# A change to a kernel

A Trainium2 kernel in raw Bass. Each change is traced through the code before it is run; then its result is given, and at the end why.

## The inputs

From the reference program:

~~~python
kernel_name = 'mk_adj_preln_d4_adj_r2_cf9ea5'
~~~

The reference program's inputs, by name, type and shape:

~~~text
x: float32 [8, 2048, 64]
adj: float32 [8, 2048, 2048]
L0_gnn_U: float32 [2048, 16]
L0_gnn_w_scale: float32 []
L1_gnn_W: float32 [64, 64]
L1_gnn_a: float32 [128, 1]
L2_gnn_W1: float32 [64, 64]
L2_gnn_b1: float32 [64]
L2_gnn_W2: float32 [64, 64]
L2_gnn_b2: float32 [64]
L2_gnn_W_ih: float32 [192, 64]
L2_gnn_b_ih: float32 [192]
L2_gnn_W_hh: float32 [192, 64]
L2_gnn_b_hh: float32 [192]
L3_gnn_gamma: float32 [64]
L3_gnn_beta: float32 [64]
L3_gnn_W: float32 [64, 64]
L3_gnn_b: float32 [64]
~~~

## The kernel

This version passes the check below. Parts that the changes do not touch are left out, as marked.

~~~python
from contextlib import ExitStack
import concourse.bass as bass
from concourse import mybir
ALU = mybir.AluOpType
ACT = mybir.ActivationFunctionType
AX = mybir.AxisListType.X
F32 = mybir.dt.float32
F16 = mybir.dt.float16
BF16 = mybir.dt.bfloat16
I32 = mybir.dt.int32
P = 128
CB = 4
MAT_SCALE = 1024.0
# ... lines 14 to 20 stand in the diff
RSQRT_STEPS = 11
LN_STEPS = 6 + RSQRT_STEPS
U_SCALE = 16.0
class Chain:
    def __init__(self, eng, sem, base):
        self.eng, self.sem, self.base, self.n = eng, sem, base, 0
    def do(self, ins):
        ins.then_inc(self.sem, 1)
        self.n += 1
    def settle(self, back=0):
        self.eng.wait_ge(self.sem, self.base + (self.n - back))
    def link(self, ins):
        self.do(ins)
        self.settle()
# ... lines 35 to 39 left out
        ch.link(eng.scalar_tensor_tensor(out=t, in0=y, scalar=-0.5, in1=y, op0=ALU.mult, op1=ALU.mult))
        ch.link(eng.tensor_tensor(t, t, x, ALU.mult))
        ch.link(eng.scalar_tensor_tensor(out=y, in0=t, scalar=1.5, in1=y, op0=ALU.add, op1=ALU.mult))
def gnn_kernel(nc, x, adj, U, w_scale, L1W, L1a, W1, b1, W2, b2, W_ih, b_ih, W_hh, b_hh,
               gamma, beta, L3W, L3b, out, xs, vs):
    B, N, C = x.shape
    R = U.shape[1]
    NB = N // P
    NQ = NB // CB
    D = C + 1
    UK = 3 * R
    chunks = [(n, k) for n in range(NB) for k in range(n // CB + 1)]
    NCH = len(chunks)
    first_chunk = [chunks.index((n, 0)) for n in range(NB)]
    off_diag = [min(CB, n - CB * k) for n, k in chunks]
    up_index = [sum(1 for c in off_diag[:i] if c > 0) for i in range(NCH)]
    NUP = sum(1 for c in off_diag if c > 0)
    TCH = NB * NQ
# ... lines 58 to 62 left out
    with ctx:
        def sb(name, shape, dt):
            return ctx.enter_context(nc.sbuf_tensor(name, shape, dt))
        def sem(name):
            return ctx.enter_context(nc.semaphore(name))
        mat = sb("mat", [P, NB, NB, 2, P], F16)
        rows = sb("rows", [P, 2, N], F32)
        cols = sb("cols", [P, 2, NB, P], F32)
        s1row = cols[:, 0, :, :].rearrange("p i c -> p (i c)")
        m1T = s1row
# ... lines 73 to 75 left out
        cat = sb("cat", [P, NB, 2 * C + 1], F32)
        h = cat[:, :, C:2 * C]
        h1 = cat[:, :, C:2 * C + 1]
        xt = sb("xt", [P, NB, C], F32)
        vec = sb("vec", [P, NB, 2 * D], F16)
        vec_d = sb("vec_d", [P, NB, 2 * D], F16)
        u_st = vec_d[:, :, :].rearrange("p i c -> p (i c)")[0:UK, 0:N]
        vout = vec_d[:, :, :].bitcast(F32)
        tmp = sb("tmp", [P, NB, D], F32)
        scr = sb("scr", [P, 6 * 512], F32)
        a_sum_b = scr[:, 0:1024].rearrange("p (s n) -> p s n", s=2)
# ... lines 87 to 93 stand in the diff
        t_w = scr[:, 1024:1280].rearrange("p (i c) -> p i c", i=CB)
        msum = scr[:, 1280:1280 + CB * D].rearrange("p (i c) -> p i c", i=CB)
        catT = scr[:, 1600:1600 + CB * P]
        yred = sb("yred", [P, 2, 8 * D], F32)
# ... lines 98 to 100 left out
        yq = sb("yq", [P, CB, C], F32)
        rsum = sb("rsum", [P, NB, NQ], F32)
# ... lines 103 to 109 stand in the diff
        ident16 = sb("ident16", [P, P], F16)
        zeros16 = sb("zeros16", [P, P], F16)
        ones16 = sb("ones16", [P, P], F16)
        onesf = sb("onesf", [P, P], F32)
        wa = sb("wa", [C, C + 2], F32)
        wa1 = sb("wa1", [C, P], F32)
        w1s = sb("w1s", [C, C], F32)
        w2s = sb("w2s", [C, C], F32)
        b1s = sb("b1s", [C, 1], F32)
        b2s = sb("b2s", [P, C], F32)
        wcat = sb("wcat", [P, 4 * C], F32)
        bias2 = sb("bias2", [C, 4 * C], F16)
        bn_sum = sb("bn_sum", [P, 2, C], F32)
        bn_part = yred[:, 1, 0:2 * C].rearrange("p (t c) -> p t c", t=2)
        bnv = sb("bnv", [C, 8], F32)
        gb = sb("gb", [C, 2], F32)
# ... lines 126 to 139 left out
        fin_v = [vec[:, :, :].bitcast(F32), vout]
        fin_x = [xt[:, :, :], tmp[:, :, 0:C]]
# ... lines 142 to 144 left out
        t_elu = scr[:, 2816:2816 + CB * C].rearrange("p (i c) -> p i c", c=C)
        tp = ctx.enter_context(nc.psum_tensor("tp", [P, 2, 512], F32))
        acc = [ctx.enter_context(nc.psum_tensor(f"acc{i}", [P, 3, 512], F32)) for i in range(2)]
        s_ps = acc[0][:, 0:2, :]
        y_ps = acc[0][:, 2, :]
        deg_ps = acc[1][:, 2, 0:NB]
        k_ps = [acc[1][:, i, :].bitcast(F16) for i in range(2)]
        wh_ps = acc[0][:, 0:2, :].rearrange("p a (i c) -> p (a i) c", c=C)
        s12_ps = acc[0][:, 2, 0:2 * NB].rearrange("p (i t) -> p i t", t=2)
        m_ps = acc[1][:, 1:3, :].rearrange("p a (i c) -> p (a i) c", c=C)
        gate_ps = [acc[i][:, 2, :].rearrange("p (i c) -> p i c", c=4 * C) for i in range(2)]
        w_in, set_pe, set_dve, set_pool = (sem(n) for n in ("w_in", "set_pe", "set_dve", "set_pool"))
        row_in = [sem(f"row_in{i}") for i in range(2)]
        col_in = [sem(f"col_in{i}") for i in range(2)]
        arow_in = [sem(f"arow_in{i}") for i in range(2)]
        x0_in, xr_in, x1_out, x1_in = (sem(n) for n in ("x0_in", "xr_in", "x1_out", "x1_in"))
        x3_out, v3_out = sem("x3_out"), sem("v3_out")
        w3_in, e_set = sem("w3_in"), sem("e_set")
        fin_in = [sem(f"fin_in{i}") for i in range(2)]
        fin_out = [sem(f"fin_out{i}") for i in range(2)]
        at_done, slog_done, sig_done, asum_done, kf_done, khi_done, klo_done, kup_t, kup_done = (
            sem(n) for n in ("at_done", "slog_done", "sig_done", "asum_done", "kf_done", "khi_done",
                             "klo_done", "kup_t", "kup_done"))
        deg_done, deg_read, dh_done, v0_hi, v0_done, y_done, y_read, x1_done = (
            sem(n) for n in ("deg_done", "deg_read", "dh_done", "v0_hi", "v0_done", "y_done", "y_read", "x1_done"))
        ln0_step, h0_ready, deg_step, y_step, v_step, f_step = (
            sem(n) for n in ("ln0_step", "h0_ready", "deg_step", "y_step", "v_step", "f_step"))
# ... lines 172 to 179 stand in the diff
            "msg_in", "msg_done", "cat_t", "cat_cp", "gate_mm", "rz_done", "pre_done", "n_done", "gru_done"))
        x3_ready, m3_in, v3_done = sem("x3_ready"), sem("m3_in"), sem("v3_done")
        f_mm, f_vt, f_vtcp, f_out, f_relu, f_y, f_add = (sem(n) for n in (
# ... lines 183 to 192 stand in the diff
            sp.dma_start(tmp[:, :, 0:R], U.rearrange("(i p) r -> p i r", p=P)).then_inc(w_in, 16)
            sp.dma_start(wsc[:, :], w_scale.partition_broadcast(P)).then_inc(w_in, 16)
# ... lines 195 to 210 left out
            def load_step(b, n, first):
                s = n % 2
                if not (first and n < 2):
                    back = first_chunk[n - 1] if n >= 2 else first_chunk[NB - 1] - NCH if n == 0 else 0
                    sp.wait_ge(asum_done, b * NCH + back)
# ... lines 216 to 220 left out
            def load_residual(b):
                sp.dma_start(xt[:, :, :], xv[b]).then_inc(xr_in, 16)
            def store_x1(b):
                sp.wait_ge(x1_done, b * NQ + NQ)
                sp.dma_start(xs[b], xt[:, :, :]).then_inc(x1_out, 16)
# ... lines 226 to 237 left out
            def load_row(b, i, first):
                s = i % 2
                if first and i < 2:
                    sp.wait_ge(asum_done, B * NCH)
                else:
                    sp.wait_ge(a2t_done, b * TCH + NQ * (i - 1))
                sp.dma_start(rows[:, s, :], adj_rows[b, i]).then_inc(arow_in[s], 16)
            def store_x3(b):
                sp.wait_ge(x3_ready, b + 1)
                sp.dma_start(xs[b], xt[:, :, :]).then_inc(x3_out, 16)
# ... lines 248 to 253 left out
            sp.dma_start(xt[:, :, :], xs[0]).then_inc(x1_in, 16)
            with sp.Fori(0, B - 1) as b:
# ... lines 256 to 259 left out
                sp.dma_start(xt[:, :, :], xs[b + 1]).then_inc(x1_in, 16)
# ... lines 261 to 267 left out
            sp.wait_ge(x3_out, B * 16)
            sp.wait_ge(v3_out, B * 16)
# ... lines 270 to 286 left out
            for s in range(2):
                sp.wait_ge(fin_out[s], 16 * (B // 2))
# ... lines 289 to 295 left out
        def _(pe):
# ... lines 297 to 305 left out
            for o in range(2):
                for i in range(NB):
                    ins = pe.transpose(acc[o][0:UK, i // 8, :].bitcast(F16)[:, (i % 8) * P:(i % 8 + 1) * P],
# ... lines 309 to 311 left out
            def k_step(b, n, late):
                for k in range(n // CB + 1):
# ... lines 314 to 319 left out
                    if not known(b, ck - 1):
                        pe.wait_ge(asum_done, b * NCH + (ck - 1))
                        pe.wait_ge(sig_done, b * NCH + (ck - 1))
                    for m in range(m0, m1):
                        src = cols[:, n % 2, m, :] if m < n else rows[:, n % 2, n * P:(n + 1) * P]
                        ins = pe.transpose(tp[:, ck % 2, (m - m0) * P:(m - m0 + 1) * P], src, ident[:, :])
                    ins.then_inc(at_done, 1)
# ... lines 327 to 333 stand in the diff
                off, u = off_diag[ck], up_index[ck]
                if off <= 0:
                    return
                pe.wait_ge(klo_done, b * NCH + (ck + 1))
# ... lines 338 to 344 left out
                for m in range(CB * k, CB * k + off):
                    for part in range(2):
                        pe.matmul(deg_ps[:, m:m + 1], mat[:, n, m, part, :], ones16[:, 0:1],
                                  start=False, stop=False, skip_group_check=True)
                        c = (m - CB * k) * 2 + part
                        ins = pe.transpose(k_ps[u % 2][:, c * P:(c + 1) * P], mat[:, n, m, part, :], ident16[:, :])
                ins.then_inc(kup_t, 1)
            def finish_k(b, late):
                while late:
# ... lines 354 to 372 stand in the diff
                k_step(0, n, late)
            finish_k(0, late)
            with pe.Fori(1, B) as b:
                for n in range(NB):
# ... lines 377 to 383 stand in the diff
                    if c >= 2:
                        pe.wait_ge(alo_done, b * TCH + (c - 1))
                    for j in range(CB):
# ... lines 387 to 400 stand in the diff
                pe.matmul(tp[:, c, 0:1], zeros16[:, :], ones16[:, 0:1], start=True, stop=True)
# ... lines 402 to 412 left out
            def layer1(b):
# ... lines 414 to 419 left out
                for c in range(NQ):
                    dst = acc[1][:, c, :] if c < 3 else tp[:, 0, :]
# ... lines 422 to 429 left out
                pe.wait_ge(b_ready, b + 1)
                for q in range(NQ):
                    a = acc[q % 2]
                    if q >= 2:
                        pe.wait_ge(acc_read, b * (3 * NQ) + (q - 1))
                    for bank in range(3):
                        pe.matmul(a[:, bank, 0:3 * 2 * D], zeros16[:, :],
                                  vec[:, 0:3, :].rearrange("p i c -> p (i c)"),
# ... lines 438 to 446 stand in the diff
                        ins.then_inc(g_used, 1)
                    pe.matmul(a[:, 2, 2 * 2 * D:3 * 2 * D], zeros16[:, :], vec[:, 0, :], start=False, stop=True,
                              skip_group_check=True).then_inc(acc_done, 1)
            def layer2(b):
                h_transposed(b, 2)
                for c in range(NQ):
                    dst = acc[0][0:C, c, :] if c < 3 else acc[1][0:C, 0, :]
# ... lines 454 to 460 left out
                for q in range(NQ):
# ... lines 462 to 477 stand in the diff
                for i in range(CB):
                    g = gate_ps[i // 2][:, i % 2, :]
                    pe.matmul(g, catT[:, i * P:(i + 1) * P], wcat[:, :], start=True, stop=False)
                    ins = pe.matmul(g, ones16[0:C, :], bias2[:, :], start=False, stop=True)
# ... lines 482 to 496 stand in the diff
                layer3(b, True)
            layer1(B - 1)
            layer2(B - 1)
            layer3(B - 1, False)
# ... lines 501 to 509 left out
            with pe.Fori(0, B // 2) as t:
                for s in range(2):
                    pe.wait_ge(fin_in[s], t * 32 + 32)
                    for q in range(NQ):
# ... lines 514 to 522 left out
                        for i in range(CB):
                            ins = pe.matmul(acc[c % 2][:, 0, i * C:(i + 1) * C], fin_vt[c % 2][0:D, i * P:(i + 1) * P],
# ... lines 525 to 528 left out
        def _(act):
            def k_sig(b, ck):
                w = (min(CB, chunks[ck][0] + 1 - CB * chunks[ck][1])) * P
                act.wait_ge(slog_done, b * NCH + (ck + 1))
                if not known(b, ck - 1):
                    act.wait_ge(kf_done, b * NCH + (ck - 1))
                act.activation(s_sig_b[:, ck % 2, 0:w], s_ps[:, ck % 2, 0:w], ACT.Sigmoid,
                               scale=1.0 / (U_SCALE * U_SCALE)).then_inc(sig_done, 1)
            def k_hi(b, ck):
                n, k = chunks[ck]
                m0, m1 = CB * k, min(CB * k + CB, n + 1)
                act.wait_ge(kf_done, b * NCH + (ck + 1))
                act.activation(mat[:, n, m0:m1, 0, :],
                               k_f32_b[:, ck % 2, 0:(m1 - m0) * P].rearrange("p (i c) -> p i c", c=P),
                               ACT.Copy).then_inc(khi_done, 1)
            def k_up(b, ck):
                n, k = chunks[ck]
                off, u = off_diag[ck], up_index[ck]
                if off <= 0:
                    return
                act.wait_ge(kup_t, b * NUP + (u + 1))
                act.activation(mat[:, CB * k:CB * k + off, n, :, :],
# ... lines 551 to 563 stand in the diff
            with act.Fori(1, B) as b:
                k_batch(b)
            def a_hi(b, c):
                i, k = c // NQ, c % NQ
                act.wait_ge(a2t_done, b * TCH + (c + 1))
                act.activation(mat[:, CB * k:CB * k + CB, i, 0, :],
                               tp[:, c % 2, :].rearrange("p (j c) -> p j c", c=P), ACT.Copy,
                               scale=MAT_SCALE).then_inc(ahi_done, 1)
            for c in range(TCH):
# ... lines 573 to 577 left out
            def layer1(b):
                h_copy(b, 1)
                for c in range(NQ):
                    act.wait_ge(s1_mm, b * NQ + (c + 1))
                    src = acc[1][:, c, :] if c < 3 else tp[:, 0, :]
                    act.activation(s1row[:, c * 512:(c + 1) * 512], src, ACT.Copy).then_inc(s1_cp, 1)
                act.wait_ge(coef_in, b + 1)
                act.activation(coef[:, :, :], coef[:, :, :], ACT.Exp).then_inc(coef_done, 1)
# ... lines 586 to 594 stand in the diff
                    act.wait_ge(m1_mm, b * NQ + (c + 1))
                    src = acc[0][0:C, c, :] if c < 3 else acc[1][0:C, 0, :]
                    act.activation(m1T[0:C, c * 512:(c + 1) * 512], src, ACT.Relu, bias=b1s[:, 0:1]).then_inc(m1_cp, 1)
                act.wait_ge(m_sum, b + 1)
                act.activation(vec[:, :, 0:C], tmp[:, :, 0:C], ACT.Relu, scale=VEC_SCALE).then_inc(v_hi, 1)
                def gate_copies(q):
                    act.wait_ge(cat_t, b * NQ + (q + 1))
                    if q >= 1:
                        act.wait_ge(gate_mm, b * NQ + q)
                    act.activation(catT, tp[:, q % 2, :], ACT.Copy).then_inc(cat_cp, 1)
                    act.wait_ge(gate_mm, b * NQ + (q + 1))
                    if q >= 1:
                        act.wait_ge(gru_done, b * NQ + q)
# ... lines 608 to 622 stand in the diff
                if follow:
                    for c in range(TCH):
                        a_hi(b + 1, c)
                    act.wait_ge(v3_out, b * 16 + 16)
            with act.Fori(0, B - 1) as b:
# ... lines 628 to 630 left out
            layer1(B - 1)
            layer2(B - 1)
            layer3(B - 1, False)
            with act.Fori(0, B // 2) as t:
                for c in range(2 * NQ):
# ... lines 636 to 640 left out
                    act.activation(fin_r[c % 2], acc[c % 2][:, 0, 0:CB * C], ACT.Relu, scale=0.99).then_inc(f_relu, 1)
        @block.gpsimd
        def _(pool):
# ... lines 644 to 655 left out
            with pool.Fori(0, B) as b:
                for ck, (n, k) in enumerate(chunks):
                    m0, m1 = CB * k, min(CB * k + CB, n + 1)
                    pool.wait_ge(khi_done, b * NCH + (ck + 1))
                    pool.tensor_tensor(mat[:, n, m0:m1, 1, :],
                                       k_f32_b[:, ck % 2, 0:(m1 - m0) * P].rearrange("p (i c) -> p i c", c=P),
# ... lines 662 to 670 stand in the diff
        @block.vector
        def _(dve):
# ... lines 673 to 692 left out
            ch.link(dve.tensor_tensor(u_nat[:, 0, :, 2 * R:3 * R], u16, u_nat[:, 0, :, 0:R], ALU.subtract))
            ch.do(dve.tensor_copy(u_nat[:, 0, :, R:2 * R], u_nat[:, 0, :, 0:R]))
            ch.do(dve.tensor_copy(u_nat[:, 1, :, 0:R], u_nat[:, 0, :, 0:R]))
            ch.do(dve.tensor_copy(u_nat[:, 1, :, R:2 * R], u_nat[:, 0, :, 2 * R:3 * R]))
            ch.do(dve.tensor_copy(u_nat[:, 1, :, 2 * R:3 * R], u_nat[:, 0, :, 0:R]))
            ch.do(dve.tensor_tensor(bsum[:, 0:2 * C], bih[:, 0:2 * C], bhh[:, 0:2 * C], ALU.add))
            ch.do(dve.tensor_copy(bsum[:, 2 * C:3 * C], bih[:, 2 * C:3 * C]))
            ch.link(dve.tensor_copy(bsum[:, 3 * C:4 * C], bhh[:, 2 * C:3 * C]))
            ch.link(dve.tensor_copy(bhi, bsum))
            ch.link(dve.tensor_tensor(blo, bsum, bhi, ALU.subtract))
            ch.do(dve.tensor_copy(bias2[0:1, :], bhi[0:1, :]))
            ch.do(dve.tensor_copy(bias2[32:33, :], blo[32:33, :]))
# ... lines 705 to 719 left out
            def k_sum(b, ck):
# ... lines 721 to 724 left out
                dve.wait_ge(at_done, b * NCH + (ck + 1))
                if not known(b, ck - 1):
                    dve.wait_ge(kf_done, b * NCH + (ck - 1))
                dve.tensor_tensor(a_sum_b[:, ck % 2, 0:w], rows[:, n % 2, CB * k * P:CB * k * P + w],
                                  tp[:, ck % 2, 0:w], ALU.add).then_inc(asum_done, 1)
            def k_mul(b, ck):
                n, k = chunks[ck]
                w = min(CB, n + 1 - CB * k) * P
                dve.wait_ge(sig_done, b * NCH + (ck + 1))
                dve.wait_ge(asum_done, b * NCH + (ck + 1))
                if not known(b, ck - 1):
                    dve.wait_ge(klo_done, b * NCH + (ck - 1))
# ... lines 737 to 739 left out
            def y_post(b, q):
                dve.wait_ge(y_done, b * NQ + (q + 1))
                if q == 0:
                    dve.wait_ge(xr_in, b * 16 + 16)
                dve.tensor_reduce(yq[:, :, :], y_ps.rearrange("p (i s c) -> p i c s", s=2, c=C), AX,
                                  ALU.add).then_inc(y_read, 1)
                dve.wait_ge(y_read, b * NQ + (q + 1))
                dve.tensor_tensor(yq[:, :, :], yq[:, :, :],
                                  dscale[:, CB * q:CB * q + CB].unsqueeze(2).to_broadcast([P, CB, C]),
                                  ALU.mult).then_inc(y_step, 1)
                dve.wait_ge(y_step, b * NQ + (q + 1))
                dve.tensor_tensor(xt[:, CB * q:CB * q + CB, :], xt[:, CB * q:CB * q + CB, :], yq[:, :, :],
                                  ALU.add).then_inc(x1_done, 1)
                dve.wait_ge(x1_done, b * NQ + (q + 1))
            def k_batch(b, last):
                for ck in range(NCH + 1):
                    n = chunks[ck][0] if ck < NCH else NB
                    if last is not None and n % CB == 0 and n > 0 and (n == NB or chunks[ck][1] == 0):
                        y_post(last, n // CB - 1)
                    if ck < NCH:
# ... lines 760 to 762 left out
                    if ck < NCH and chunks[ck][1] == 0:
# ... lines 764 to 768 left out
                ch = Chain(dve, deg_step, b * DEG_STEPS)
                dve.wait_ge(kf_done, b * NCH + NCH)
# ... lines 771 to 777 left out
                ch.do(dve.tensor_scalar(dscale, dinv, wsc[:, 0:1], UNSCALE, ALU.mult, ALU.mult))
# ... lines 779 to 781 left out
                dve.scalar_tensor_tensor(out=vec[:, :, C:2 * C], in0=tmp[:, :, 0:C], scalar=VEC_SCALE,
                                         in1=vec[:, :, 0:C], op0=ALU.mult, op1=ALU.subtract).then_inc(v0_done, 1)
                assert ch.n == DEG_STEPS, ch.n
            k_batch(0, None)
            with dve.Fori(1, B) as b:
                k_batch(b, b - 1)
            def a_lo(b, c):
                i, k = c // NQ, c % NQ
                dve.wait_ge(ahi_done, b * TCH + (c + 1))
                dve.scalar_tensor_tensor(out=mat[:, CB * k:CB * k + CB, i, 1, :],
                                         in0=tp[:, c % 2, :].rearrange("p (j c) -> p j c", c=P), scalar=MAT_SCALE,
# ... lines 793 to 802 stand in the diff
                return v[:, CB * q:CB * q + CB].unsqueeze(2).to_broadcast([P, CB, C])
            def layer1(b, ch):
                dve.wait_ge(x1_in, b * 16 + 16)
                layer_norm(ch, xt[:, :, :], h_ready)
                s1, s2 = s12_ps[:, :, 0], s12_ps[:, :, 1]
                dve.wait_ge(wh_mm, b + 1)
                dve.tensor_reduce(small[:, 0:1], s2, AX, ALU.max).then_inc(mx_in, 1)
# ... lines 810 to 815 left out
                ch.link(dve.scalar_tensor_tensor(out=tn, in0=var, scalar=0.2, in1=var, op0=ALU.mult, op1=ALU.max))
                ch.do(dve.tensor_tensor(coef[:, 0, :], var, tn, ALU.subtract))
# ... lines 818 to 824 stand in the diff
                ch.link(dve.tensor_scalar(coef[:, 2:4, :], coef[:, 2:4, :], ATT_SCALE, None, ALU.mult))
                for t in range(2):
                    w = coef[:, 2 + t, :]
                    if t == 1:
                        ch.settle()
                    ch.do(dve.tensor_tensor(tmp[:, :, 0:C], wh_ps, wide(w), ALU.mult))
                    dve.tensor_copy(tmp[:, :, C:D], w.unsqueeze(2)).then_inc(bw_ready, 1)
                    dve.wait_ge(bw_hi, b * 2 + (t + 1))
                    v = (vec, vec_d)[t]
                    ins = dve.tensor_tensor(v[:, :, D:2 * D], tmp[:, :, :], v[:, :, 0:D], ALU.subtract)
                    if t == 0:
                        ch.do(ins)
# ... lines 837 to 856 stand in the diff
                    for bank in range(3):
                        k = min(3, 2 * CB - 3 * bank)
                        ins = dve.tensor_reduce(nsum[:, 3 * bank:3 * bank + k, :],
                                                a[:, bank, 0:k * 2 * D].rearrange("p (i s c) -> p i c s", s=2, c=D),
                                                AX, ALU.add)
                    ins.then_inc(acc_read, 1)
                    dve.wait_ge(acc_read, b * (3 * NQ) + (q + 1))
                    for t in range(2):
                        ch.do(dve.tensor_tensor(nwt[:, CB * t:CB * t + CB, :], nsum[:, CB * t:CB * t + CB, :],
                                                coef[:, t, CB * q:CB * q + CB].unsqueeze(2).to_broadcast([P, CB, D]),
                                                ALU.mult))
                    ch.settle()
                    ch.link(dve.tensor_tensor(nsum[:, 0:CB, :], nwt[:, 0:CB, :], nwt[:, CB:2 * CB, :], ALU.add))
                    den = tn[:, 0:CB]
                    ch.link(dve.reciprocal(den.unsqueeze(2), nsum[:, 0:CB, C:D]))
                    ch.link(dve.tensor_tensor(yq[:, :, :], nsum[:, 0:CB, 0:C],
                                              den.unsqueeze(2).to_broadcast([P, CB, C]), ALU.mult))
                    dve.tensor_scalar(t_elu, yq[:, :, :], 0.0, None, ALU.min).then_inc(elu_in, 1)
                    return q
                def post_end(q):
                    dve.wait_ge(elu_exp, b * NQ + (q + 1))
                    ch.link(dve.scalar_tensor_tensor(out=yq[:, :, :], in0=yq[:, :, :], scalar=0.0, in1=t_elu,
                                                     op0=ALU.max, op1=ALU.add))
# ... lines 880 to 893 stand in the diff
            def layer2(b, ch):
                layer_norm(ch, xt[:, :, :], h_ready)
# ... lines 896 to 898 left out
                ch.do(dve.memset(vec[:, :, C:D], VEC_SCALE))
                ch.do(dve.memset(vec[:, :, 2 * D - 1:2 * D], 0.0))
                dve.wait_ge(v_hi, b * 2 + 1)
                ch.link(dve.tensor_scalar(tmp[:, :, 0:C], tmp[:, :, 0:C], 0.0, VEC_SCALE, ALU.max, ALU.mult))
                dve.tensor_tensor(vec[:, :, D:D + C], tmp[:, :, 0:C], vec[:, :, 0:C], ALU.subtract).then_inc(v_ready, 1)
                def message(q):
                    dve.wait_ge(acc_done, b * (3 * NQ) + NQ + (q + 1))
                    if q >= 1:
                        dve.wait_ge(msg_done, b * NQ + q)
                    for k in range(2):
                        ins = dve.tensor_reduce(msum[:, 2 * k:2 * k + 2, :],
                                                acc[q % 2][:, k, 0:4 * D].rearrange("p (i s c) -> p i c s", s=2, c=D),
                                                AX, ALU.add)
                    ins.then_inc(acc_read, 1)
                    dve.wait_ge(acc_read, b * (3 * NQ) + NQ + (q + 1))
# ... lines 914 to 920 stand in the diff
                        ch.do(dve.scalar_tensor_tensor(out=t_w[:, s, :], in0=t_rz[:, s, 0:C], scalar=1.0,
                                                       in1=gate_ps[k][:, :, 3 * C:4 * C], op0=ALU.add, op1=ALU.mult))
                    ch.settle()
                    for k in range(2):
                        s = slice(2 * k, 2 * k + 2)
# ... lines 926 to 931 stand in the diff
                                                     op0=ALU.add, op1=ALU.mult))
# ... lines 933 to 942 stand in the diff
                dve.wait_ge(x3_ready, b + 1)
                rsqrt(ch, dve, dinv, deg, tn)
                ch.do(dve.tensor_tensor(tmp[:, :, 0:C], h, wide(dinv), ALU.mult))
# ... lines 946 to 949 left out
                dve.scalar_tensor_tensor(out=vec[:, :, D:2 * D], in0=tmp[:, :, :], scalar=VEC_SCALE,
                                         in1=vec[:, :, 0:D], op0=ALU.mult, op1=ALU.subtract).then_inc(v_ready, 1)
                dve.wait_ge(v_ready, b * 2 + 2)
                ch.link(dve.tensor_tensor(tmp[:, :, 0:C], h, h, ALU.mult))
                ch.do(dve.tensor_reduce(bn_part[:, 0, :], h.rearrange("p i c -> p c i"), AX, ALU.add))
                ch.link(dve.tensor_reduce(bn_part[:, 1, :], tmp[:, :, 0:C].rearrange("p i c -> p c i"), AX, ALU.add))
                ch.link(dve.tensor_tensor(bn_sum[:, :, :], bn_sum[:, :, :], bn_part[:, :, :], ALU.add))
                def post(q):
                    ch.settle()
                    dve.wait_ge(acc_done, b * (3 * NQ) + 2 * NQ + (q + 1))
                    for k in range(2):
                        ins = dve.tensor_reduce(msum[:, 2 * k:2 * k + 2, :],
                                                acc[q % 2][:, k, 0:4 * D].rearrange("p (i s c) -> p i c s", s=2, c=D),
                                                AX, ALU.add)
                    ins.then_inc(acc_read, 1)
                    dve.wait_ge(acc_read, b * (3 * NQ) + 2 * NQ + (q + 1))
                    ch.link(dve.tensor_tensor(msum, msum, sqd[:, CB * q:CB * q + CB].unsqueeze(2)
                                              .to_broadcast([P, CB, D]), ALU.mult))
                    ins = dve.tensor_tensor(vout[:, CB * q:CB * q + CB, :], msum, h1[:, CB * q:CB * q + CB, :], ALU.add)
                    if q == NQ - 1:
                        ins.then_inc(v3_done, 1)
                    else:
                        ch.do(ins)
# ... lines 973 to 981 stand in the diff
            def layers(b, follow):
                ch = Chain(dve, v_step, b * V_STEPS)
                layer1(b, ch)
                layer2(b, ch)
                layer3(b, ch, follow)
                assert ch.n == V_STEPS, ch.n
            with dve.Fori(0, B - 1) as b:
                layers(b, True)
            layers(B - 1, False)
# ... lines 991 to 995 left out
            ch.link(dve.tensor_scalar(bnv[:, 0:2], tp[0:C, 0, 0:2], 1.0 / (B * N), None, ALU.mult))
            ch.link(dve.tensor_tensor(vr, mu, mu, ALU.mult))
            ch.link(dve.tensor_tensor(vr, ex2, vr, ALU.subtract))
# ... lines 999 to 1002 left out
            ch.link(dve.tensor_tensor(sh, gb[:, 1:2], t1, ALU.subtract))
            ch.do(dve.tensor_scalar(fold[:, 0:C], ident[0:C, 0:C], sc, None, ALU.mult))
# ... lines 1005 to 1009 left out
            with dve.Fori(0, B // 2) as t:
                for s in range(2):
                    dve.wait_ge(fin_in[s], t * 32 + 32)
                    for q in range(NQ):
                        c = s * NQ + q
                        dve.wait_ge(f_relu, t * (2 * NQ) + (c + 1))
                        dve.scalar_tensor_tensor(out=fin_y[c % 2], in0=acc[c % 2][:, 0, 0:CB * C], scalar=0.01,
                                                 in1=fin_r[c % 2], op0=ALU.mult, op1=ALU.add).then_inc(f_y, 1)
                        dve.wait_ge(f_y, t * (2 * NQ) + (c + 1))
                        xq = fin_x[s][:, CB * q:CB * q + CB, :]
# ... lines 1020 to 1042 left out
~~~

## The check

Each version is built for the chip and then run in the instruction-level simulator with its race detector on. The run must end, and the outputs must be finite and agree with the reference within bounds. A version can fail by a data race, a semaphore race, a deadlock, NaN or inf, wrong values, a read of memory that it has not written, or a refusal by the build. The simulator fills memory that was never written with NaN and refuses most reads of bytes that still belong to an earlier tile. The race detector takes semaphore waits and drains, with what follows from them, as order. Queue order serves between TensorE's matmuls and transposes, except in the row-tile case below; on another engine it does not order a compute instruction's write after an earlier compute instruction's read, whatever the distance. It also counts as data races, when nothing orders them, two engines on one PSUM bank and 32-partition quadrant, reads included; two matmuls from different row tiles of one tiling mode into one bank and quadrant; and two Pool instructions in which different Q7 cores both read or both write the same 16 partitions, the cores being counted from each operand's start partition. A wait on an engine's compute instruction covers its earlier compute instructions. Most reads of SBUF or PSUM bytes last written under another tensor's name are refused, padding included.

## Change 1, to the kernel above

~~~diff
--- before.py
+++ after.py
@@ -14,7 +14,9 @@
 VEC_SCALE = 64.0
 UNSCALE = 1.0 / (MAT_SCALE * VEC_SCALE)
 ATT_SCALE = 1024.0
-RING = 3
+RING = 5
+LATE = 4
+STEEP = float(2 ** 40)
 LN_EPS = 1e-5
 BN_EPS = 1e-5
 DEG_EPS = 1e-12
@@ -87,7 +89,7 @@
         s_sig_b = scr[:, 1024:2048].rearrange("p (s n) -> p s n", s=2)
         k_f32_b = scr[:, 2048:3072].rearrange("p (s n) -> p s n", s=2)
         half = scr[:, :].bitcast(F16).rearrange("p (s n) -> p s n", n=512)
-        pos_b, mask_b, g1_b, g2_b = (half[:, a:z, :] for a, z in ((0, 2), (2, 5), (5, 8), (8, 11)))
+        pos_b, neg_b = half[:, 0:RING, :], half[:, RING:2 * RING, :]
         t_rz = scr[:, 0:512].rearrange("p (i c) -> p i c", i=CB)
         t_pre = scr[:, 512:768].rearrange("p (i c) -> p i c", i=CB)
         t_n = scr[:, 768:1024].rearrange("p (i c) -> p i c", i=CB)
@@ -103,7 +105,7 @@
         st = sb("st", [P, 8, NB], F32)
         mean, var, rstd, tn, dscale, deg, dinv, sqd = (st[:, i, :] for i in range(8))
         coef = sb("coef", [P, 4, NB], F32)
-        s2neg = sb("s2neg", [P, NB], F32)
+        s2st = sb("s2st", [P, NB], F32)
         small = sb("small", [P, 4], F32)
         wsc = sb("wsc", [P, 1], F32)
         ident = sb("ident", [P, P], F32)
@@ -172,8 +174,9 @@
         a2t_done, ahi_done, alo_done = (sem(n) for n in ("a2t_done", "ahi_done", "alo_done"))
         h_ready, ht_t, ht_cp, wh_mm, s1_mm, s1_cp, mx_in, mx_t, mx_r, mx_b = (sem(n) for n in (
             "h_ready", "ht_t", "ht_cp", "wh_mm", "s1_mm", "s1_cp", "mx_in", "mx_t", "mx_r", "mx_b"))
-        coef_in, coef_done, bw_ready, bw_hi, b_ready, g1_done, g2_done, g_used = (sem(n) for n in (
-            "coef_in", "coef_done", "bw_ready", "bw_hi", "b_ready", "g1_done", "g2_done", "g_used"))
+        nb_done = sem("nb_done")
+        coef_in, coef_done, bw_ready, bw_hi, b_ready, g1_done, g2_pool, g2_dve, pos_done, g_used = (sem(n) for n in (
+            "coef_in", "coef_done", "bw_ready", "bw_hi", "b_ready", "g1_done", "g2_pool", "g2_dve", "pos_done", "g_used"))
         acc_done, acc_read, elu_in, elu_exp, m1_mm, m1_cp, m_mm, m_sum, v_hi, v_ready = (sem(n) for n in (
             "acc_done", "acc_read", "elu_in", "elu_exp", "m1_mm", "m1_cp", "m_mm", "m_sum", "v_hi", "v_ready"))
         msg_in, msg_done, cat_t, cat_cp, gate_mm, rz_done, pre_done, n_done, gru_done = (sem(n) for n in (
@@ -183,10 +186,13 @@
             "f_mm", "f_vt", "f_vtcp", "f_out", "f_relu", "f_y", "f_add"))
         def known(b, k):
             return isinstance(b, int) and b * NCH + k <= 0
+        def pool_g2(g):
+            return g - g // 3
+        POOL_G2 = pool_g2(TCH)
         block = ctx.enter_context(nc.Block())
         W_DMAS = 17
         SET_POOL, SET_IDENT, SET_WAT, SET_WA, SET_DVE = 10, 1, 16, 20, 22
-        DEG_STEPS, V_STEPS = 3 + RSQRT_STEPS, 266
+        DEG_STEPS, V_STEPS = 3 + RSQRT_STEPS, 138
         F_SUMS, F_FOLD, F_ALL = 1, 21, 22
         @block.sync
         def _(sp):
@@ -327,7 +333,7 @@
                     pe.matmul(s_ps[:, ck % 2, 0:(m1 - m0) * P], u_st[:, n * P:(n + 1) * P],
                               u_mv[:, m0 * P:m1 * P], start=True, stop=True).then_inc(slog_done, 1)
                     late.append(ck)
-                    if len(late) > 2:
+                    if len(late) > LATE:
                         upper(b, late.pop(0))
             def upper(b, ck):
                 n, k = chunks[ck]
@@ -354,19 +360,21 @@
                     upper(b, late.pop(0))
                 pe.matmul(deg_ps, zeros16[:, :], zeros16[:, 0:NB], start=False, stop=True,
                           skip_group_check=True).then_inc(deg_done, 1)
-            def y_block(b, i):
-                if i == 0:
+            def y_block(b, i, part=None):
+                if part is not None and part > 0:
+                    pass
+                elif i == 0:
                     pe.wait_ge(v0_done, b + 1)
                     pe.wait_ge(kup_done, b * NUP + NUP)
-                if i % CB == 0 and i > 0:
+                elif i % CB == 0:
                     pe.wait_ge(y_read, b * NQ + i // CB)
                 o = (i % CB) * P
-                for j in range(NB):
+                for j in range(NB) if part is None else range(CB * part, CB * part + CB):
                     pe.matmul(y_ps[:, o:o + P], mat[:, j, i, 0, :], vec[:, j, 0:2 * C],
                               start=(j == 0), stop=False, skip_group_check=True)
                     ins = pe.matmul(y_ps[:, o:o + C], mat[:, j, i, 1, :], vec[:, j, 0:C],
                                     start=False, stop=(j == NB - 1), skip_group_check=True)
-                if i % CB == CB - 1:
+                if i % CB == CB - 1 and part in (None, NQ - 1):
                     ins.then_inc(y_done, 1)
             late = []
             for n in range(NB):
@@ -377,7 +385,7 @@
                     y_block(b - 1, n)
                     k_step(b, n, late)
                 finish_k(b, late)
-            def a_step(b, i):
+            def a_step(b, i, beside=None):
                 pe.wait_ge(arow_in[i % 2], b * (16 * USES) + 16 * (i // 2 + 1))
                 for k in range(NQ):
                     c = i * NQ + k
@@ -387,14 +395,16 @@
                         ins = pe.transpose(tp[:, c % 2, j * P:(j + 1) * P],
                                            rows[:, i % 2, (CB * k + j) * P:(CB * k + j + 1) * P], ident[:, :])
                     ins.then_inc(a2t_done, 1)
+                    if beside is not None:
+                        beside(k)
+            y_block(B - 1, 0)
             for n in range(NB):
-                y_block(B - 1, n)
-                a_step(0, n)
-            def vec_block(a, o, i, ins_vec):
-                for j in range(NB):
-                    pe.matmul(a[:, o:o + 2 * D], mat[:, j, i, 0, :], ins_vec[:, j, :],
+                a_step(0, n, (lambda k: y_block(B - 1, n + 1, k)) if n + 1 < NB else None)
+            def vec_part(a, o, i, js):
+                for j in js:
+                    pe.matmul(a[:, o:o + 2 * D], mat[:, j, i, 0, :], vec[:, j, :],
                               start=(j == 0), stop=False, skip_group_check=True)
-                    ins = pe.matmul(a[:, o:o + D], mat[:, j, i, 1, :], ins_vec[:, j, 0:D],
+                    ins = pe.matmul(a[:, o:o + D], mat[:, j, i, 1, :], vec[:, j, 0:D],
                                     start=False, stop=(j == NB - 1), skip_group_check=True)
                 return ins
             def full_array(c):
@@ -438,9 +448,12 @@
                                   start=True, stop=False, skip_group_check=True)
                     for j in range(NB):
                         g = q * NB + j
-                        pe.wait_ge(g2_done, b * TCH + (g + 1))
+                        if g % 3 < 2:
+                            pe.wait_ge(g2_pool, b * POOL_G2 + pool_g2(g + 1))
+                        else:
+                            pe.wait_ge(g2_dve, b * (TCH - POOL_G2) + (g + 1 - pool_g2(g + 1)))
                         for s in range(2 * CB):
-                            m = (g1_b, g2_b)[s // CB][:, g % RING, (s % CB) * P:(s % CB + 1) * P]
+                            m = (pos_b, neg_b)[s // CB][:, g % RING, (s % CB) * P:(s % CB + 1) * P]
                             ins = pe.matmul(a[:, s // 3, (s % 3) * 2 * D:(s % 3 + 1) * 2 * D], m,
                                             (vec, vec_d)[s // CB][:, j, :], start=False,
                                             stop=(j == NB - 1), skip_group_check=True)
@@ -462,16 +475,21 @@
                     if q >= 2:
                         pe.wait_ge(acc_read, b * (3 * NQ) + NQ + (q - 1))
                     for i in range(CB):
-                        ins = vec_block(acc[q % 2][:, i // 2, :], (i % 2) * 2 * D, CB * q + i, vec)
-                    ins.then_inc(acc_done, 1)
-                    if q >= 1:
-                        gates(b, q - 1)
+                        ins = vec_part(acc[q % 2][:, i // 2, :], (i % 2) * 2 * D, CB * q + i, range(NB))
+                        if i == CB - 1:
+                            ins.then_inc(acc_done, 1)
+                        if q >= 1 and i == 1:
+                            cat_transposed(b, q - 1)
+                        if q >= 1 and i == 2:
+                            gates(b, q - 1)
+                cat_transposed(b, NQ - 1)
                 gates(b, NQ - 1)
-            def gates(b, q):
+            def cat_transposed(b, q):
                 pe.wait_ge(msg_done, b * NQ + (q + 1))
                 for i in range(CB):
                     ins = pe.transpose(tp[:, q % 2, i * P:(i + 1) * P], cat[:, CB * q + i, 0:2 * C], ident[:, :])
                 ins.then_inc(cat_t, 1)
+            def gates(b, q):
                 pe.wait_ge(cat_cp, b * NQ + (q + 1))
                 if q >= 1:
                     pe.wait_ge(pre_done, b * NQ + q)
@@ -482,15 +500,21 @@
                 ins.then_inc(gate_mm, 1)
             def layer3(b, follow):
                 pe.wait_ge(v_ready, b * 2 + 2)
-                for q in range(NQ):
-                    if q >= 2:
+                def block_part(i, k):
+                    q = i // CB
+                    if q >= 2 and i % CB == 0 and k == 0:
                         pe.wait_ge(acc_read, b * (3 * NQ) + 2 * NQ + (q - 1))
-                    for i in range(CB):
-                        ins = vec_block(acc[q % 2][:, i // 2, :], (i % 2) * 2 * D, CB * q + i, vec)
-                        if i == CB - 1:
-                            ins.then_inc(acc_done, 1)
-                        if follow:
-                            a_step(b + 1, CB * q + i)
+                    ins = vec_part(acc[q % 2][:, (i % CB) // 2, :], (i % 2) * 2 * D, i, range(CB * k, CB * k + CB))
+                    if i % CB == CB - 1 and k == NQ - 1:
+                        ins.then_inc(acc_done, 1)
+                for k in range(NQ):
+                    block_part(0, k)
+                for i in range(NB):
+                    if follow:
+                        a_step(b + 1, i, (lambda k: block_part(i + 1, k)) if i + 1 < NB else None)
+                    elif i + 1 < NB:
+                        for k in range(NQ):
+                            block_part(i + 1, k)
             with pe.Fori(0, B - 1) as b:
                 layer1(b)
                 layer2(b)
@@ -551,13 +575,13 @@
                                k_ps[u % 2][:, 0:off * 2 * P].rearrange("p (m s c) -> p m s c", s=2, c=P),
                                ACT.Copy).then_inc(kup_done, 1)
             def k_batch(b):
-                for ck in range(NCH + 3):
+                for ck in range(NCH + LATE + 1):
                     if ck < NCH:
                         k_sig(b, ck)
                     if 1 <= ck <= NCH:
                         k_hi(b, ck - 1)
-                    if ck >= 3:
-                        k_up(b, ck - 3)
+                    if ck >= LATE + 1:
+                        k_up(b, ck - LATE - 1)
                 act.wait_ge(dh_done, b + 1)
                 act.activation(vec[:, :, 0:C], tmp[:, :, 0:C], ACT.Copy, scale=VEC_SCALE).then_inc(v0_hi, 1)
             k_batch(0)
@@ -586,9 +610,18 @@
                 for t in range(2):
                     act.wait_ge(bw_ready, b * 2 + (t + 1))
                     act.activation((vec, vec_d)[t][:, :, 0:D], tmp[:, :, :], ACT.Copy).then_inc(bw_hi, 1)
-                for q in range(NQ):
-                    act.wait_ge(elu_in, b * NQ + (q + 1))
-                    act.activation(t_elu, t_elu, ACT.Exp).then_inc(elu_exp, 1)
+                for g in range(TCH):
+                    q, j = g // NB, g % NB
+                    if g >= RING:
+                        act.wait_ge(g_used, b * TCH + (g - RING + 1))
+                    act.activation(pos_b[:, g % RING, :], s1row[:, q * 512:(q + 1) * 512], ACT.Sigmoid,
+                                   bias=s2st[:, j:j + 1], scale=STEEP).then_inc(pos_done, 1)
+                    if q >= 1 and j == 5:
+                        elu(b, q - 1)
+                elu(b, NQ - 1)
+            def elu(b, q):
+                act.wait_ge(elu_in, b * NQ + (q + 1))
+                act.activation(t_elu, t_elu, ACT.Exp).then_inc(elu_exp, 1)
             def layer2(b):
                 h_copy(b, 2)
                 for c in range(NQ):
@@ -608,15 +641,19 @@
                     for i in range(2):
                         ins = act.activation(t_rz[:, 2 * i:2 * i + 2, :], gate_ps[i][:, :, 0:2 * C], ACT.Tanh, scale=0.5)
                     ins.then_inc(rz_done, 1)
+                def n_gate(q):
                     act.wait_ge(pre_done, b * NQ + (q + 1))
                     act.activation(t_n, t_pre, ACT.Tanh).then_inc(n_done, 1)
                 for q in range(NQ):
+                    if q >= 1:
+                        gate_copies(q - 1)
                     act.wait_ge(msg_in, b * NQ + (q + 1))
                     act.activation(cat[:, CB * q:CB * q + CB, 0:C], msum[:, :, 0:C], ACT.Relu,
                                    scale=UNSCALE).then_inc(msg_done, 1)
                     if q >= 1:
-                        gate_copies(q - 1)
+                        n_gate(q - 1)
                 gate_copies(NQ - 1)
+                n_gate(NQ - 1)
             def layer3(b, follow):
                 act.wait_ge(m3_in, b + 1)
                 act.activation(vec[:, :, 0:D], tmp[:, :, :], ACT.Copy, scale=VEC_SCALE).then_inc(v_hi, 1)
@@ -662,9 +699,10 @@
                                        mat[:, n, m0:m1, 0, :], ALU.subtract).then_inc(klo_done, 1)
             with pool.Fori(0, B) as b:
                 for g in range(TCH):
-                    pool.wait_ge(g1_done, b * TCH + (g + 1))
-                    pool.tensor_tensor(g2_b[:, g % RING, :], mask_b[:, g % RING, :], g1_b[:, g % RING, :],
-                                       ALU.subtract).then_inc(g2_done, 1)
+                    if g % 3 < 2:
+                        pool.wait_ge(g1_done, b * TCH + (g + 1))
+                        pool.tensor_tensor(neg_b[:, g % RING, :], neg_b[:, g % RING, :], pos_b[:, g % RING, :],
+                                           ALU.subtract).then_inc(g2_pool, 1)
             pool.wait_ge(x3_ready, B)
             pool.memset(e_last[:, 0:C], 0.0).then_inc(e_set, 1)
             pool.memset(e_last[:, C:D], 1.0).then_inc(e_set, 1)
@@ -793,10 +831,9 @@
                                          in1=mat[:, CB * k:CB * k + CB, i, 0, :], op0=ALU.mult,
                                          op1=ALU.subtract).then_inc(alo_done, 1)
             for c in range(TCH):
-                if c % (NQ * CB) == 0 and c > 0:
-                    y_post(B - 1, c // (NQ * CB) - 1)
+                if c % (NQ * CB) == NQ * (CB - 1):
+                    y_post(B - 1, c // (NQ * CB))
                 a_lo(0, c)
-            y_post(B - 1, NQ - 1)
             def wide(v, q=None):
                 if q is None:
                     return v.unsqueeze(2).to_broadcast([P, NB, C])
@@ -818,7 +855,7 @@
                 ch.do(dve.scalar_tensor_tensor(out=coef[:, 1, :], in0=var, scalar=0.2, in1=tn, op0=ALU.mult,
                                                op1=ALU.subtract))
                 ch.do(dve.tensor_scalar(coef[:, 2, :], s2, top, None, ALU.subtract))
-                ch.do(dve.tensor_scalar(s2neg[:, :], s2, -1.0, None, ALU.mult))
+                ch.do(dve.tensor_scalar(s2st[:, :], s2, STEEP, None, ALU.mult))
                 ch.settle(1)
                 dve.tensor_scalar(coef[:, 3, :], coef[:, 2, :], 0.2, None, ALU.mult).then_inc(coef_in, 1)
                 dve.wait_ge(coef_done, b + 1)
@@ -837,20 +874,22 @@
                     else:
                         ins.then_inc(b_ready, 1)
                 dve.wait_ge(s1_cp, b * NQ + NQ)
-                def masks(g):
+                def neighbours(g):
                     q, j = g // NB, g % NB
                     if g >= RING:
                         dve.wait_ge(g_used, b * TCH + (g - RING + 1))
-                    ch.do(dve.tensor_scalar(mask_b[:, g % RING, :].rearrange("p (i c) -> p i c", c=P),
-                                            mat[:, j, CB * q:CB * q + CB, 0, :], 0.0, None, ALU.is_gt))
-                    if g >= 2:
-                        dve.wait_ge(g1_done, b * TCH + (g - 1))
-                    ch.do(dve.tensor_scalar(pos_b[:, g % 2, :], s1row[:, q * 512:(q + 1) * 512], s2neg[:, j:j + 1],
-                                            None, ALU.is_gt))
-                def positive(g, back):
-                    ch.settle(back)
-                    dve.tensor_tensor(g1_b[:, g % RING, :], mask_b[:, g % RING, :], pos_b[:, g % 2, :],
+                    dve.tensor_scalar(neg_b[:, g % RING, :].rearrange("p (i c) -> p i c", c=P),
+                                      mat[:, j, CB * q:CB * q + CB, 0, :], 0.0, None, ALU.is_gt).then_inc(nb_done, 1)
+                def positive(g):
+                    dve.wait_ge(nb_done, b * TCH + (g + 1))
+                    dve.wait_ge(pos_done, b * TCH + (g + 1))
+                    dve.tensor_tensor(pos_b[:, g % RING, :], neg_b[:, g % RING, :], pos_b[:, g % RING, :],
                                       ALU.mult).then_inc(g1_done, 1)
+                def negative(g):
+                    if g % 3 == 2:
+                        dve.wait_ge(g1_done, b * TCH + (g + 1))
+                        dve.tensor_tensor(neg_b[:, g % RING, :], neg_b[:, g % RING, :], pos_b[:, g % RING, :],
+                                          ALU.subtract).then_inc(g2_dve, 1)
                 def post(q):
                     a = acc[q % 2]
                     dve.wait_ge(acc_done, b * (3 * NQ) + (q + 1))
@@ -880,14 +919,16 @@
                     x_q = xt[:, CB * q:CB * q + CB, :]
                     ch.link(dve.scalar_tensor_tensor(out=x_q, in0=yq[:, :, :], scalar=-1.0, in1=x_q,
                                                      op0=ALU.add, op1=ALU.add))
-                for g in range(TCH + 1):
+                for g in range(TCH + 2):
                     if g < TCH:
-                        masks(g)
-                    if g >= 1:
-                        positive(g - 1, 2 if g < TCH else 0)
-                    if g >= NB and g % NB == 3:
+                        neighbours(g)
+                    if 1 <= g <= TCH:
+                        positive(g - 1)
+                    if g >= 2:
+                        negative(g - 2)
+                    if NB <= g < TCH and g % NB == 4:
                         post(g // NB - 1)
-                    if g >= NB and g % NB == 5:
+                    if NB <= g < TCH and g % NB == 8:
                         post_end(g // NB - 1)
                 post(NQ - 1)
                 post_end(NQ - 1)
@@ -914,7 +955,6 @@
                     dve.tensor_scalar(deg[:, CB * q:CB * q + CB].unsqueeze(2), msum[:, :, C:D], UNSCALE, None,
                                       ALU.mult).then_inc(msg_in, 1)
                 def gru(q):
-                    hq, xq = h[:, CB * q:CB * q + CB, :], xt[:, CB * q:CB * q + CB, :]
                     dve.wait_ge(rz_done, b * NQ + (q + 1))
                     for k in range(2):
                         s = slice(2 * k, 2 * k + 2)
@@ -926,6 +966,8 @@
                         ins = dve.scalar_tensor_tensor(out=t_pre[:, s, :], in0=t_w[:, s, :], scalar=0.5,
                                                        in1=gate_ps[k][:, :, 2 * C:3 * C], op0=ALU.mult, op1=ALU.add)
                     ins.then_inc(pre_done, 1)
+                def gru_end(q):
+                    hq, xq = h[:, CB * q:CB * q + CB, :], xt[:, CB * q:CB * q + CB, :]
                     dve.wait_ge(n_done, b * NQ + (q + 1))
                     ch.link(dve.tensor_tensor(t_w, hq, t_n, ALU.subtract))
                     ch.link(dve.scalar_tensor_tensor(out=t_w, in0=t_rz[:, :, C:2 * C], scalar=1.0, in1=t_w,
@@ -933,10 +975,13 @@
                     ch.link(dve.scalar_tensor_tensor(out=t_w, in0=t_w, scalar=0.5, in1=t_n, op0=ALU.mult, op1=ALU.add))
                     dve.tensor_tensor(xq, xq, t_w, ALU.add).then_inc(gru_done, 1)
                 for q in range(NQ):
+                    if q >= 1:
+                        gru(q - 1)
                     message(q)
                     if q >= 1:
-                        gru(q - 1)
+                        gru_end(q - 1)
                 gru(NQ - 1)
+                gru_end(NQ - 1)
                 dve.wait_ge(gru_done, b * NQ + NQ)
             def layer3(b, ch, follow):
                 layer_norm(ch, xt[:, :, :], x3_ready)
@@ -973,9 +1018,8 @@
                 if follow:
                     for c in range(TCH):
                         a_lo(b + 1, c)
-                        if c % (NQ * CB) == 3 and c > 3:
-                            post(c // (NQ * CB) - 1)
-                    post(NQ - 1)
+                        if c % (NQ * CB) == NQ * (CB - 1) + 1:
+                            post(c // (NQ * CB))
                 else:
                     for q in range(NQ):
                         post(q)
~~~

### Trace

1. The hunks in order.
   - Constants: RING 3→5, new LATE=4, STEEP=2^40.
   - `half` slots: `pos_b` is 0..4 and `neg_b` is 5..9.
   - `s2neg`→`s2st`.
   - Semaphores: `g2_done` is replaced by `g2_pool` and `g2_dve`; `nb_done` and `pos_done` are new.
   - `pool_g2`, POOL_G2, V_STEPS 266→138.
   - PE: `late` depth; `y_block` in parts; `a_step(beside)`; `vec_part`; layer1 waits; layer2 split into `cat_transposed` and `gates`; layer3 `block_part`.
   - ACT: `k_up` lag, Sigmoid masks, `elu`, `n_gate`.
   - Pool: two of every three subtracts.
   - DVE: `y_post` placement, `s2st`, `neighbours`/`positive`/`negative`, `gru`/`gru_end`, layer3 `post` placement.

2. Sizes. `gate_ps` splits 512 columns as i × 4C, and `t_w` gives 256 columns to CB=4, so C=64 and D=65. The `c < 3 else` branches fit NQ=4, NB=16, TCH=64. `scr` as fp16 has 12 slots of 512. `pos_b` covers fp32 columns 0..1280 and `neg_b` covers 1280..2560. `t_elu` starts at 2816, so nothing overlaps it while the ring runs.

3. Counts. `masks` made 2 `ch.do` calls for each of 64 g, and the new functions make none: 266−128=138. `pool_g2(64)`=64−21=43, which leaves 21 for DVE (g=2,5,…,62). PE waits: g=0 pool 1, g=1 pool 2, g=2 dve 3−2=1, g=3 pool 4−1=3, g=62 dve 63−42=21, g=63 pool 64−21=43. All match the increments.

4. ACT reads `s1row`, which ACT itself wrote. Is that ordered? The `s1_cp` copies come before the Exp that increments `coef_done`. DVE waits `coef_done`, later increments `bw_ready`, and ACT waits `bw_ready` before the first Sigmoid. The read-after-write is closed. `s2st` is written before the instruction that increments `coef_in`, and ACT waits `coef_in`. Its rewrite in the next batch follows DVE's waits on all 64 `pos_done`.

5. Slot reuse. ACT at g=5 waits `g_used` 1, so PE has consumed g=0. PE waited `g2_pool`, Pool had waited `g1_done`, and DVE had waited `pos_done` and `nb_done`. That chain covers every earlier access to both slots. DVE's `neighbours(5)` has the same wait. For g%3==2, PE waits `g2_dve`, whose producer waited `g1_done`. PE's read of `pos_b` is covered because the g2 increment follows g1.

6. Ring slots used before RING trips. Could ACT's `pos_b` writes race with `t_rz`, `t_pre`, `t_n`, `t_w` or `a_sum_b`? `coef_in` comes from DVE after its uses in the previous phase, and DVE had waited `n_done` and `acc_done` from ACT and PE. `neg_b` covers `msum` and `catT`. The last `msum` read precedes linked layer-norm steps on DVE, and `catT` was read before `gate_mm`, hence before `n_done`. ACT's later write of `m1T` over `s1row` goes through `m1_mm`, which needs `h_ready` from DVE after all `pos_done`. Closed.

7. Layer1 progress, middle trip q=1. At g=20 DVE runs `neighbours(20)` (needs `g_used` 16), `positive(19)`, `negative(18)`, then `post(0)`, which waits for `acc_done` 1. PE needs the g2 of g=15, supplied earlier. ACT writes pos 21 (needs `g_used` 17, available since g=16 is fully supplied), then waits `elu_in` 1 from that `post(0)`. DVE at g=23 needs pos 22, which ACT writes after the elu. `post_end(0)` is at g=24. PE at q=2 needs `acc_read` from `post(0)`. At the end DVE g=65 runs `negative(63)`, a no-op, then `post(3)`, while ACT sits in `elu(3)`. There is no cycle.

8. Values. The old mask is s1 > −s2; the new one is sigmoid(2^40·(s1+s2)). The Trainium skill gives scale·in+bias as one fused step. For |s1+s2| above about 2e-11 the result is 0 or 1. Nearer zero it blends two weights that coincide there, since both leaky branches meet at 0. Arguments of about 1e12 are finite in fp32 and the result lies in [0,1]. The mask difference neg−pos keeps that split consistent. No fault.

9. `late` depth. PE at ck does `upper(ck-4)`; ACT at ck does `k_up(ck-5)`. `upper(y)` runs after slog y+4. The buffer user u−2 is at chunk ≤ y−2, and its `k_up` sits at ACT iteration ≤ y+3, which needs slog y+3, already issued. Lines 338–344 are left out, but a wait on u−2 can be met. `k_hi` and `k_up` write row n with m≤n and column n, and `y_block(b-1, n)` has read those columns. Closed.

10. `y_block` beside `a_step`. `a_step(0,n)` leads to writes of `mat[:, .., n]`; the parts read column n+1, and block n was issued wholly earlier. `y_done` for q=0 comes at block 3 part 3, after transpose c=11. DVE waits for it before `a_lo` 12. PE's next y part, in `a_step(3)` k=0, waits `y_read` 1, and DVE supplies it. For the last, block 15 ends after c=59 and `y_post(3)` is at c=60. Between `y_done` and `y_read`, PE writes only `tp`, so no bank is shared. `y_post(0)` also needs `xr_in`; the call that places `load_residual` is left out.

11. Layer3. `block_part(0,k)` runs first, then block i+1 beside `a_step(i)`. `acc_done` for q follows c=16q+11 and `post(q)` is after `a_lo` 16q+13. Block 8 (c=28) waits for `post(0)`, placed at c=13. Groups open one at a time in a bank; a start on the second half clears bits only, and the first half is already complete. Closed.

12. Layer2, q=1.
   - PE: vec i=0,1, `cat_transposed(0)` (needs `msg_done` 1), i=2, `gates(0)` (`cat_cp` 1), i=3, `acc_done` 2.
   - ACT: `gate_copies(0)`, relu on `msg_in` 2, `n_gate(0)`.
   - DVE: `gru(0)`, `message(1)`, `gru_end(0)`.
   
   Each wait meets something already issued upstream. At q=2 `gates(1)` needs `pre_done` 1 and `gate_copies(1)` needs `gru_done` 1, both from DVE's previous trip. In the tail, `gru_done` 3 needs `n_done` 3, given in ACT's trip 3.

13. `t_w` write-after-read on DVE. `gru_end(0)` ends with an unlinked add reading `t_w`, and `gru(1)` then writes `t_w`. `gru(1)` first waits `rz_done` 2; ACT waited `gru_done` 1 before that tanh, so the read is covered. In `gru_end`, overwriting `t_w` after the `t_pre` op is covered by `n_done`, since ACT waited `pre_done`. Gate banks (bank 2) are rewritten only after `pre_done`; message reads banks 0 and 1.

14. Legality. Sigmoid takes a [P,1] F32 bias and SBUF operands. Pool touches only SBUF, and all operands start at partition 0. The semaphore count rises by three, far below 256, the count on the core, of which some are reserved. Every renamed buffer is written before it is read.

15. Weighing. No fault was found. The riskiest new access is ACT's Sigmoid reading its own `s1row`, closed by `act.wait_ge(bw_ready, b * 2 + (t + 1))` behind DVE's `coef_done` wait. Next is `t_w`, closed by `gru_done` ahead of `rz_done`. The remaining doubt lies in the left-out SP order. The forecast is a pass.

Verdict before the run: it passes the check (chance of passing: 86 in 100).

### Result

The version passed the check.

## Why change 1 passed

A near version deadlocked:

~~~text
DeadlockException: Deadlock detected!
simulate(): machine quiescent with 56 timeline(s) still parked — deadlock:
  core 0 I-10263: parked on SemWait { wait: SyncWait { sync_type: semaphore, id: 164, ant_name: Some("g1_done"), wait_mode: sem_ge_reg, wait_value: None, wait_reg: Some("Pool_tmp_10260") }, receive_overhead_ns: 35 }
  core 0 I-11457: parked on SemWait { wait: SyncWait { sync_type: semaphore, id: 146, ant_name: Some("ahi_done"), wait_mode: sem_ge_imm, wait_value: Some(14), wait_reg: None }, receive_overhead_ns: 7 }
[cut]
~~~

From that version to this one:

~~~diff
--- before.py
+++ after.py
@@ -832,8 +832,7 @@
                                          op1=ALU.subtract).then_inc(alo_done, 1)
             for c in range(TCH):
-                if c % (NQ * CB) == 0 and c > 0:
-                    y_post(B - 1, c // (NQ * CB) - 1)
+                if c % (NQ * CB) == NQ * (CB - 1):
+                    y_post(B - 1, c // (NQ * CB))
                 a_lo(0, c)
-            y_post(B - 1, NQ - 1)
             def wide(v, q=None):
                 if q is None:
@@ -1020,7 +1019,6 @@
                     for c in range(TCH):
                         a_lo(b + 1, c)
-                        if c % (NQ * CB) == 3 and c > 3:
-                            post(c // (NQ * CB) - 1)
-                    post(NQ - 1)
+                        if c % (NQ * CB) == NQ * (CB - 1) + 1:
+                            post(c // (NQ * CB))
                 else:
                     for q in range(NQ):
~~~

The easiest place to break was PE's new interleave. `a_step(0, 3, ...)` issues the transposes for c=12, then calls `y_block(B - 1, 4, 0)`, which waits `pe.wait_ge(y_read, b * NQ + i // CB)` for quarter 0. The DVE must therefore run `y_post` for quarter 0 without needing c=13. `if c % (NQ * CB) == NQ * (CB - 1):` places it before `a_lo` 12, and later ones before 28, 44 and 60. Each `y_done` comes one transpose group earlier, after c=11, 27, 43 and 59, so the DVE's wait can be met too.

The near version called `y_post` only before `a_lo` 16. PE stopped on `y_read` after a2t 13, and ACT could finish only 13 `a_hi`. The DVE then stood in `a_lo(0, 13)` on `ahi_done` 14: the message prints that value, and as an immediate, which fits the literal batch 0. The Pool's `g1_done` wait is downstream. That PE was parked on `y_read` is inferred, because the message is cut.

The rule comes from the code: each queue is in order, so a wait must be met by something that does not lie behind it. In layer3 the old placement (`post(0)` after `a_lo` 19) still comes before block 8's `acc_read` wait beside c=28, so by count that half of the edit was not what deadlocked (not run alone).

On a chip. No chip run of this version is shown, and a pass in the simulator leaves that open.

The trace in hindsight. The forecast was right. Step 10 decided it: `y_done` after c=11, the `y_read` wait in `a_step(3)` k=0, and `y_post` ahead of `a_lo` 12. Step 11 gives the matching layer3 counts. Step 15 ranks Sigmoid's read of `s1row` and the reuse of `t_w` as riskiest, though the near run shows the `y_read` handshake was the tight one. Steps 6 (the lines around `m1_mm`), 9 (the `kup_done` wait in `upper`) and 10 (the placement of `load_residual`) rested on left-out lines. "far below 256" in step 14 was a guess, as no total is printed. The pass settles these doubts for the simulator's check only.

To carry over. When PE work that waits for a DVE read is moved between transposes the DVE also drains, check that the DVE's read comes before its wait for the first transpose group that PE issues after that wait.
